# A change to a kernel

A Trainium2 kernel in raw Bass. Each change is traced through the code before it is run; then its result is given, and at the end why.

## The inputs

From the reference program:

~~~python
kernel_name = 'mk_audio_tower_d1_tok_audfeat256_r4_84e5c6'
~~~

The reference program's inputs, by name, type and shape:

~~~text
x: float32 [32, 256, 64]
L0_tok_w: float32 [64]
L0_tok_b: float32 [1]
L0_attn_Wq: float32 [64, 64]
L0_attn_bq: float32 [64]
L0_attn_Wk: float32 [64, 64]
L0_attn_bk: float32 [64]
L0_attn_Wv: float32 [64, 64]
L0_attn_bv: float32 [64]
L0_attn_Wo: float32 [64, 64]
L0_attn_bo: float32 [64]
L0_ffn_gamma: float32 [64]
L0_ffn_beta: float32 [64]
L0_ffn_Wr: float32 [64, 8]
L0_ffn_br: float32 [8]
L0_ffn_W1: float32 [8, 64, 128]
L0_ffn_b1: float32 [8, 128]
L0_ffn_W2: float32 [8, 128, 64]
L0_ffn_b2: float32 [8, 64]
~~~

## The kernel

This version passes the check below. Parts that the changes do not touch are left out, as marked.

~~~python
import concourse.bass as bass
from concourse import mybir
from concourse.alu_op_type import AluOpType as ALU
from contextlib import ExitStack
def audio_tower_kernel(
    nc: bass.Bass,
    x: bass.AP,
    tok_w: bass.AP,
    tok_b: bass.AP,
    Wq: bass.AP,
    bq: bass.AP,
    Wk: bass.AP,
    bk: bass.AP,
    Wv: bass.AP,
    bv: bass.AP,
    Wo: bass.AP,
    bo: bass.AP,
    gamma: bass.AP,
    beta: bass.AP,
    Wr: bass.AP,
    br: bass.AP,
    W1: bass.AP,
# ... lines 23 to 26 left out
):
# ... lines 28 to 31 left out
    ACT = mybir.ActivationFunctionType
    AX = mybir.AxisListType
    B, N, D = x.shape
    S = out.shape[1]
    P = 128
    T = N // P
    R = 2
    Q = S // R
    NE, HID = W1.shape[0], W1.shape[2]
    PAIRS = B // 2
    UNITS = PAIRS // 2
    TT = 2 * T
    G = 2 * R
    TU = 2 * G
    C = 2 * S
    VX = D + 2
    SCALE = float(D) ** -0.5
    EPS = 1e-5
    x_tiles = x.rearrange("b (t p) d -> p (b t) d", p=P)
    h_sorted = nc.dram_tensor("h_sorted", (B * N, D), fp32).ap()
# ... lines 52 to 54 left out
    with ctx:
        def sb(name, shape, dt=fp32):
            return ctx.enter_context(nc.sbuf_tensor(name, shape, dt))
        def sem(name):
            return ctx.enter_context(nc.semaphore(name))
        ident = sb("ident", [P, P])
        later = sb("later", [P, T * P])
        ones_bf = sb("ones_bf", [P, 1], bf16)
# ... lines 63 to 72 left out
        bqk_col = sb("bqk_col", [P, 1])
        bv_col = sb("bv_col", [D, 1])
        wqk_hi = sb("wqk_hi", [P, 2 * D], fp32r)
        wqk_lo = sb("wqk_lo", [P, 2 * D], fp32r)
        wvx_hi = sb("wvx_hi", [P, VX], fp32r)
        wvx_lo = sb("wvx_lo", [P, VX], fp32r)
# ... lines 79 to 98 left out
        X = sb("X", [P, B * T, D])
# ... lines 100 to 102 left out
        score = [sb(f"score{i}", [P, TT]) for i in range(2)]
        expneg = sb("expneg", [P, TT])
# ... lines 105 to 107 left out
        greater = sb("greater", [P, 2, (T + 1) * P], bf16)
# ... lines 109 to 120 left out
        zT = [sb(f"zT{i}", [P, C], fp32r) for i in range(2)]
        qk = [sb(f"qk{i}", [P, C]) for i in range(2)]
        k0 = [sb(f"k0_{i}", [P, C]) for i in range(2)]
# ... lines 124 to 126 left out
        E = [sb(f"E{i}", [Q, G, S]) for i in range(2)]
        den = [sb(f"den{i}", [Q, G]) for i in range(2)]
        ET = [sb(f"ET{i}", [Q, R * S]) for i in range(2)]
        OT = sb("OT", [P, S])
# ... lines 131 to 168 left out
        acc = [sb(f"acc{i}", [P, C]) for i in range(2)]
        y = sb("y", [Q, PAIRS, G, D])
        PS = [ctx.enter_context(nc.psum_tensor(f"PS{i}", [P, 512], fp32)) for i in range(8)]
        srow = PS[0]
        zT_ps = PS[1][:, 0:C]
        qk_ps = PS[2][:, 0:C]
        v_ps, csum_ps = PS[3][0:Q, 0:G * VX], PS[3][:, G * VX:G * VX + TT]
        S_ps = [PS[4], PS[5]]
        ET_ps = [PS[6], PS[7]]
        OT_ps = PS[6][:, 0:S]
        back_ps = PS[7][0:Q, 0:R * P]
# ... lines 180 to 182 left out
        aux_ps = PS[7]
        x_in = [sem(f"x_in{i}") for i in range(4)]
        cst_in, attn_in, ffn_in, w1_in = sem("cst_in"), sem("attn_in"), sem("ffn_in"), sem("w1_in")
        N_CST, N_ATTN, N_FFN, N_W1 = 3, 12, 9, 2
        pool_prep, pool_cst, pe_prep, act_prep, dve_prep = (
            sem("pool_prep"), sem("pool_cst"), sem("pe_prep"), sem("act_prep"), sem("dve_prep"))
        PRE = 6
        pre = sem("pre")
        expneg_ok, srow_ok, csum_ok = sem("expneg_ok"), sem("srow_ok"), sem("csum_ok")
        CMP, RANK = TT, 2
        cmp_ok, ranked = sem("cmp_ok"), sem("ranked")
        scattered = [sem(f"scattered{i}") for i in range(2)]
        h0_in = [sem(f"h0_in{i}") for i in range(2)]
        NRM = 4
        nrm = sem("nrm")
        hb_ok, sq_ok, rstd_ok, z_ok, zhi_ok, zlo_ok = (
            sem("hb_ok"), sem("sq_ok"), sem("rstd_ok"), sem("z_ok"), sem("zhi_ok"), sem("zlo_ok"))
        zTp_ok, zT_ok = sem("zTp_ok"), sem("zT_ok")
        qkv_ok, qk_ok, k0_ok, v_ok = sem("qkv_ok"), sem("qk_ok"), sem("k0_ok"), sem("v_ok")
        S_ok, max_ok, exp_ok = sem("S_ok"), sem("max_ok"), sem("exp_ok")
        MAX, SCL, FIN = 3, 3, 2
        scaled = sem("scaled")
        ETp_ok, ET_ok, OTp_ok, OT_ok, back_ok = (
            sem("ETp_ok"), sem("ET_ok"), sem("OTp_ok"), sem("OT_ok"), sem("back_ok"))
        h1_ok = sem("h1_ok")
        LN = 5
        ln, usq_ok, urstd_ok, uhi_ok, ulo_ok = (
            sem("ln"), sem("usq_ok"), sem("urstd_ok"), sem("uhi_ok"), sem("ulo_ok"))
        uTp_ok, uT_ok = sem("uTp_ok"), sem("uT_ok")
        lgp_ok = sem("lgp_ok")
        TOP = 23
        top, tanh_ok = sem("top"), sem("tanh_ok")
        mTp_ok, mT_ok = sem("mTp_ok"), sem("mT_ok")
        mbp_ok, mb_ok = sem("mbp_ok"), sem("mb_ok")
        hidp_ok, hid_ok, yp_ok, ye_ok, acc_ok = (
            sem("hidp_ok"), sem("hid_ok"), sem("yp_ok"), sem("ye_ok"), sem("acc_ok"))
        backB_ok, y_ok = sem("backB_ok"), sem("y_ok")
        stored = sem("stored")
        block = ctx.enter_context(nc.Block())
        def item(half, j, lag, count):
            m = half + (j - lag) // 2
            n = 2 * half + (j - lag)
            if isinstance(half, int) and not 0 <= n < count:
                return None
            return n, m, (j - lag) % 2
        A_LAG, B_LAG = 8, 3
        def run_a(eng, step):
            for s in range(A_LAG):
                step(s // 2, s % 2)
            with eng.Fori(A_LAG // 2, PAIRS // 2) as half:
                step(half, 0)
                step(half, 1)
            for s in range(PAIRS, PAIRS + A_LAG):
                step(s // 2, s % 2)
        def run_b(eng, step):
            for s in range(B_LAG + 1):
                step(s // 2, s % 2)
            with eng.Fori((B_LAG + 1) // 2, UNITS // 2) as half:
                step(half, 0)
                step(half, 1)
            for s in range(UNITS, UNITS + B_LAG):
                step(s // 2, s % 2)
        def first(n, k=1):
            return isinstance(n, int) and n < k
        @block.sync
        def _(sp):
# ... lines 249 to 260 left out
            sp.dma_start(wo_nat[:, :], Wo).then_inc(attn_in, 16)
            sp.dma_start(bqk_col[0:D, :], bq.unsqueeze(1)).then_inc(attn_in, 16)
            sp.dma_start(bqk_col[D:P, :], bk.unsqueeze(1)).then_inc(attn_in, 16)
            sp.dma_start(bv_col[:, :], bv.unsqueeze(1)).then_inc(attn_in, 16)
            sp.dma_start(vbias[:, D:D + 1], bq[0:1].partition_broadcast(Q)).then_inc(attn_in, 16)
            sp.dma_start(vbias[:, D + 1:VX], bk[0:1].partition_broadcast(Q)).then_inc(attn_in, 16)
            a, b = TT * cuts[3], TT * cuts[4]
            sp.dma_start(X[:, a:b, :], x_tiles[:, a:b, :]).then_inc(x_in[3], 16)
# ... lines 269 to 278 left out
            def step_a(half, j):
                it = item(half, j, 2, PAIRS)
                if it:
                    n, m, i = it
                    sp.wait_ge(scattered[i], 16 * TT * (m + 1))
                    sp.dma_start(H0[i][:, :, :].rearrange("p (b r) d -> p b (r d)", b=2),
                                 h_rows[:, bass.ds(2 * n, 2), :]).then_inc(h0_in[i], 16)
            run_a(sp, step_a)
            def step_b(half, j):
                it = item(half, j, 3, UNITS)
                if it:
                    n, m, i = it
                    sp.wait_ge(y_ok, n + 1)
                    sp.dma_start(out_rows[:, bass.ds(4 * n, 4), :],
                                 y[:, bass.ds(2 * n, 2), :, :].rearrange("p c (b r) d -> p (c b) (r d)", r=R))\
                        .then_inc(stored, 16)
# ... lines 295 to 297 left out
        def _(pool):
            pool.memset(ident[:, :], 0.0).then_inc(pool_prep, 1)
            pool.memset(later[:, :], 1.0).then_inc(pool_prep, 1)
            pool.memset(ones_bf[:, :], 1.0).then_inc(pool_prep, 1)
            pool.memset(neg_half[:, :], -0.5).then_inc(pool_prep, 1)
            pool.wait_ge(pool_prep, 4)
# ... lines 304 to 307 left out
            pool.iota(row_index[:, :], pattern=[[N, B], [P, T]], base=0, channel_multiplier=1,
                      allow_small_or_imprecise_dtypes=True).then_inc(pool_prep, 1)
            pool.iota(falling[:, :], pattern=[[-1, NE]], base=NE, channel_multiplier=0,
                      allow_small_or_imprecise_dtypes=True).then_inc(pool_prep, 1)
            for i in range(2):
                pool.memset(k0[i][:, :], 0.0).then_inc(pool_prep, 1)
                pool.memset(mT[i][:, :].bitcast(fp32), 0.0).then_inc(pool_prep, 1)
            pool.memset(pick[:, :, :, :], 0.0).then_inc(pool_prep, 1)
# ... lines 316 to 322 left out
            def step_a(half, j):
                send = item(half, j, 1, PAIRS)
                it = item(half, j, 3, PAIRS)
                if it:
                    n, m, i = it
                    pool.wait_ge(h0_in[i], 16 * (m + 1))
                    pool.wait_ge(pool_prep, POOL_PREP)
                    pool.tensor_tensor(H1[:, bass.ds(n, 1), :].rearrange("p a (g d) -> p (a g) d", d=D),
                                       H0[i][:, :, :], bo_bc[0:Q, None, :].to_broadcast([Q, G, D]), ALU.add)\
                        .then_inc(hb_ok, 1)
                it = item(half, j, 4, PAIRS)
                if it:
                    n, m, i = it
                    pool.wait_ge(zhi_ok, n + 1)
                    pool.tensor_tensor(zsplit[i][:, :, 1, :], z[:, :, :], zsplit[i][:, :, 0, :], ALU.subtract)\
                        .then_inc(zlo_ok, 1)
                if send:
                    pool.wait_ge(pre, PRE * (send[0] + 1))
                    pool.wait_ge(ranked, RANK * (send[0] + 1))
                    if not first(send[0], 2):
                        pool.wait_ge(hb_ok, send[0] - 1)
                it = item(half, j, 3, PAIRS)
                if it:
                    n, m, i = it
                    if not first(n):
                        pool.wait_ge(z_ok, n)
                    pool.wait_ge(nrm, NRM * (n + 1))
                    pool.tensor_tensor(rstd[:, :], hvar_eps[:, :], neg_half[:, 0:G], ALU.pow).then_inc(rstd_ok, 1)
                if send:
                    n, m, i = send
                    for t in range(TT):
                        pool.indirect_dma_start(
                            out=h_sorted[:, :],
                            out_offset=bass.IndirectOffsetOnAxis(ap=row_of[i][:, t:t + 1], axis=0),
                            in_=h[i][:, t, :], in_offset=None).then_inc(scattered[i], 16)
            run_a(pool, step_a)
            def step_b(half, j):
                nxt, main = item(half, j, 0, UNITS), item(half, j, 2, UNITS)
                for e in range(1, NE):
                    if main:
# ... lines 363 to 380 left out
        def _(act):
            act.wait_ge(pe_prep, 1)
            act.activation(wqk_hi[:, :], PS[0][:, 0:2 * D], ACT.Copy).then_inc(act_prep, 1)
            act.activation(woT[:, :], PS[1][0:D, 0:D], ACT.Copy).then_inc(act_prep, 1)
            act.wait_ge(pe_prep, 2)
            act.activation(wvx_hi[:, 0:D], PS[2][:, 0:D], ACT.Copy).then_inc(act_prep, 1)
            act.activation(wvx_hi[:, D:VX], PS[0][:, 0:D + 1:D], ACT.Copy).then_inc(act_prep, 1)
            act.activation(vbias[:, 0:D], PS[2][0:Q, D:2 * D], ACT.Copy).then_inc(act_prep, 1)
            act.wait_ge(dve_prep, 5)
            act.activation(w1_hi[:, :, :], w1_g[:, :, :], ACT.Copy).then_inc(act_prep, 1)
            act.wait_ge(pool_prep, POOL_PREP)
            act.activation(wr_split[:, 0, :], wr_g[:, :], ACT.Copy).then_inc(act_prep, 1)
            act.activation(spread[:, :, :], pick[:, :, :, :].rearrange("p e c d -> p e (c d)"), ACT.Copy)\
                .then_inc(act_prep, 1)
            def step_a(half, j):
                it = item(half, j, 5, PAIRS)
                if it:
                    n, m, i = it
                    act.wait_ge(zTp_ok, n + 1)
                    if not first(n, 2):
                        act.wait_ge(qkv_ok, n - 1)
                    act.activation(zT[i][:, :], zT_ps, ACT.Copy).then_inc(zT_ok, 1)
                it = item(half, j, 4, PAIRS)
                if it:
                    n, m, i = it
                    act.wait_ge(z_ok, n + 1)
                    if not first(n, 2):
                        act.wait_ge(zTp_ok, n - 1)
                        act.wait_ge(zlo_ok, n - 1)
                    act.activation(zsplit[i][:, :, 0, :], z[:, :, :], ACT.Copy).then_inc(zhi_ok, 1)
                it = item(half, j, 3, PAIRS)
                if it:
                    n, m, i = it
                    act.wait_ge(nrm, NRM * n + 2)
                    act.activation(sq[:, :, :], hc[:, :, :], ACT.Square, scale=D ** -0.5).then_inc(sq_ok, 1)
                it = item(half, j, 7, PAIRS)
                if it:
                    n, m, i = it
                    for b in range(2):
                        act.wait_ge(ETp_ok, 2 * n + b + 1)
                        if not first(n):
                            act.wait_ge(OTp_ok, n)
                        act.activation(ET[b][:, :], ET_ps[b][0:Q, 0:R * S], ACT.Copy).then_inc(ET_ok, 1)
                it = item(half, j, 0, PAIRS)
                if it:
                    n, m, i = it
                    act.wait_ge(pre, PRE * n + 3)
                    act.activation(expneg[:, :], score[i][:, :], ACT.Exp, scale=-1.0).then_inc(expneg_ok, 1)
                it = item(half, j, 6, PAIRS)
                if it:
                    n, m, i = it
                    act.wait_ge(max_ok, MAX * (n + 1))
                    if not first(n, 2):
                        act.wait_ge(ETp_ok, 2 * (n - 1))
                        act.wait_ge(scaled, SCL * (n - 1))
                    for g in range(G):
                        last = act.activation(E[i][:, g, :], S_ps[g // R][0:Q, (g % R) * S:(g % R + 1) * S],
                                              ACT.Exp, bias=nmax[i][:, g:g + 1], scale=SCALE,
                                              accum_out=den[i][:, g:g + 1])
                    last.then_inc(exp_ok, 1)
                it = item(half, j, 5, PAIRS)
                if it:
                    n, m, i = it
                    act.wait_ge(qkv_ok, n + 1)
                    if not first(n, 2):
                        act.wait_ge(S_ok, 2 * (n - 1))
                        act.wait_ge(k0_ok, n - 1)
                    act.activation(qk[i][:, :], qk_ps, ACT.Identity, bias=bqk_col[:, 0:1]).then_inc(qk_ok, 1)
                it = item(half, j, 7, PAIRS)
                if it:
                    n, m, i = it
                    act.wait_ge(OTp_ok, n + 1)
                    if not first(n):
                        act.wait_ge(back_ok, n)
                    act.activation(OT[:, :], OT_ps, ACT.Copy).then_inc(OT_ok, 1)
            run_a(act, step_a)
            def mix_out(it, e):
                n, m, i = it
                k = NE * n + e
                act.wait_ge(mbp_ok, k + 1)
                if not first(n) or e >= 2:
                    act.wait_ge(ye_ok, k - 1)
                act.activation(mb[e % 2][:, :], mb_ps[:, 0:C], ACT.Copy).then_inc(mb_ok, 1)
            def step_b(half, j):
                nxt, prep, main, prev = (item(half, j, lag, UNITS) for lag in range(4))
                for e in range(NE):
                    if main and e >= 1:
                        mix_out(main, e - 1)
                    if prev and e == 0:
                        mix_out(prev, NE - 1)
                    if nxt and e == 2:
                        n, m, i = nxt
                        act.wait_ge(ln, LN * n + 2)
                        act.activation(usq[:, :, :], uc[:, :, :], ACT.Square, scale=((1.0 + EPS) / D) ** 0.5)\
                            .then_inc(usq_ok, 1)
                    if main:
                        n, m, i = main
                        k = NE * n + e
                        for c in range(2):
# ... lines 480 to 482 left out
                            act.activation(hid[e % 2][c][:, :], hid_ps[e % 2][c][:, 0:C], ACT.Gelu,
                                           bias=b1_eff[:, e:e + 1]).then_inc(hid_ok, 1)
                    if prep and e < 2:
                        n, m, i = prep
                        act.wait_ge(uTp_ok, 2 * n + e + 1)
                        act.activation(uT[i][e][:, :], aux_ps[:, 0:C], ACT.Copy).then_inc(uT_ok, 1)
                    if main and e == 0:
                        n, m, i = main
                        act.wait_ge(mTp_ok, n + 1)
                        act.activation(mT[i][0:4 * NE, :], mb_ps[0:4 * NE, 0:C], ACT.Copy).then_inc(mT_ok, 1)
                    if prep and e == 5:
                        n, m, i = prep
                        act.wait_ge(top, TOP * n + 15)
                        act.activation(tanh[:, :], gap[:, :], ACT.Tanh, scale=0.5).then_inc(tanh_ok, 1)
                    if nxt and e == 6:
                        n, m, i = nxt
                        act.wait_ge(ln, LN * (n + 1))
                        if not first(n):
                            act.wait_ge(uTp_ok, 2 * n)
                        act.activation(usplit[:, :, 0, :], uz[:, :, :], ACT.Copy).then_inc(uhi_ok, 1)
            run_b(act, step_b)
        @block.tensor
        def _(pe):
# ... lines 506 to 510 left out
            pe.wait_ge(act_prep, 2)
            pe.matmul(PS[2][:, 0:D], wv_nat[:, :, :].rearrange("o c d -> o (c d)"), woT[:, :], start=True, stop=True)
            pe.matmul(PS[2][0:Q, D:2 * D], bv_col[:, 0:1].to_broadcast([D, Q]), woT[:, :],
                      start=True, stop=True).then_inc(pe_prep, 1)
            pe.wait_ge(ffn_in, 16 * N_FFN)
            pe.wait_ge(w1_in, 16 * (N_W1 + 1))
            for e in range(NE):
                pe.matmul(PS[3][:, e:e + 1], w1_raw[0:D, e, :], beta_col[:, :], start=True, stop=True)
            pe.matmul(PS[3][0:Q, 3 * NE:4 * NE], beta_col[:, 0:1].to_broadcast([D, Q]), wr_raw[0:D, :],
                      start=True, stop=True)
            pe.transpose(PS[3][:, NE:2 * NE], b1_nat[:, :], ident[0:NE, 0:NE])
            pe.transpose(PS[3][:, 2 * NE:3 * NE], b2_nat[:, :], ident[0:NE, 0:NE]).then_inc(pe_prep, 1)
            pe.wait_ge(act_prep, 5)
            pe.wait_ge(dve_prep, DVE_PREP_PSUM)
            def step_a(half, j):
                it = item(half, j, 6, PAIRS)
                if it:
                    n, m, i = it
                    pe.wait_ge(qk_ok, n + 1)
                    pe.wait_ge(k0_ok, n + 1)
                    if not first(n):
                        pe.wait_ge(exp_ok, n)
                    for b in range(2):
                        for qt in range(R):
                            c0 = b * S + qt * Q
                            last = pe.matmul(S_ps[b][0:Q, qt * S:(qt + 1) * S], qk[i][:, c0:c0 + Q],
                                             k0[i][:, b * S:(b + 1) * S], start=True, stop=True)
                        last.then_inc(S_ok, 1)
                beats, project = item(half, j, 1, PAIRS), item(half, j, 5, PAIRS)
                if beats:
                    n, m, i = beats
                    pe.wait_ge(cmp_ok, CMP * (n + 1))
                    v_before = item(half, j, 6, PAIRS)
                    if v_before:
                        pe.wait_ge(v_ok, v_before[0] + 1)
                    for b in range(2):
                        for t in range(T):
                            col = csum_ps[:, T * b + t:T * b + t + 1]
                            for a in range(t + 1):
                                c0 = a * T * P + (t - a) * P
                                last = pe.matmul(col, greater[:, b, c0:c0 + P], ones_bf[:, :],
                                                 start=(a == 0), stop=(a == t))
                    last.then_inc(csum_ok, 1)
                if project:
                    n, m, i = project
                    pe.wait_ge(zlo_ok, n + 1)
                    if not first(n):
                        pe.wait_ge(zT_ok, n)
                    for g in range(G):
                        last = pe.transpose(zT_ps[:, g * Q:(g + 1) * Q],
                                            zsplit[i][:, g, :, :].rearrange("p c d -> p (c d)").bitcast(fp32),
                                            ident[0:Q, 0:Q])
                    last.then_inc(zTp_ok, 1)
                it = item(half, j, 7, PAIRS)
                if it:
                    n, m, i = it
                    pe.wait_ge(exp_ok, n + 1)
                    if not first(n):
                        pe.wait_ge(OT_ok, n)
                    for b in range(2):
                        if b == 1 and not first(n):
                            pe.wait_ge(h1_ok, FIN * (n - 1) + 1)
                        for kt in range(R):
                            for qt in range(R):
                                last = pe.transpose(ET_ps[b][0:Q, kt * S + qt * Q:kt * S + (qt + 1) * Q],
                                                    E[i][:, R * b + qt, kt * Q:(kt + 1) * Q], ident[0:Q, 0:Q])
                        last.then_inc(ETp_ok, 1)
                if project:
                    n, m, i = project
                    pe.wait_ge(zT_ok, n + 1)
                    if not first(n):
                        pe.wait_ge(qk_ok, n)
                        pe.wait_ge(v_ok, n)
                    if beats:
                        pe.wait_ge(ranked, RANK * beats[0] + 1)
                    pe.matmul(qk_ps, wqk_hi[:, :], zT[i][:, :], start=True, stop=False)
                    pe.matmul(qk_ps, wqk_lo[:, :], zT[i][:, :], start=False, stop=True)
                    for g in range(G):
                        for w in (wvx_hi, wvx_lo):
                            last = pe.matmul(v_ps[:, g * VX:(g + 1) * VX], zT[i][:, g * Q:(g + 1) * Q], w[:, :],
                                             start=(w is wvx_hi), stop=(w is wvx_lo))
                    last.then_inc(qkv_ok, 1)
                it = item(half, j, 7, PAIRS)
                if it:
                    n, m, i = it
                    pe.wait_ge(v_ok, n + 1)
                    for b in range(2):
                        pe.wait_ge(ET_ok, 2 * n + b + 1)
                        for kt in range(R):
                            last = pe.matmul(OT_ps[b * D:(b + 1) * D, :], v[i][:, R * b + kt, 0:D],
                                             ET[b][:, kt * S:(kt + 1) * S], start=(kt == 0), stop=(kt == R - 1))
                    last.then_inc(OTp_ok, 1)
                it = item(half, j, 0, PAIRS)
                if it:
                    n, m, i = it
                    pe.wait_ge(pre, PRE * n + 3)
                    if not first(n):
                        pe.wait_ge(cmp_ok, CMP * n)
                    for t in range(TT):
                        last = pe.transpose(srow[:, t * P:(t + 1) * P],
                                            score[i][:, t:t + 1].to_broadcast([P, P]), ident[:, :])
                    last.then_inc(srow_ok, 1)
                it = item(half, j, 7, PAIRS)
                if it:
                    n, m, i = it
                    pe.wait_ge(OT_ok, n + 1)
                    pe.wait_ge(ET_ok, 2 * (n + 1))
                    for r in range(R):
                        last = pe.transpose(back_ps[:, r * P:(r + 1) * P], OT[:, r * Q:(r + 1) * Q], ident[:, :])
                    last.then_inc(back_ok, 1)
            run_a(pe, step_a)
            pe.wait_ge(h1_ok, FIN * PAIRS)
            pe.wait_ge(act_prep, ACT_PREP)
            pe.wait_ge(dve_prep, DVE_PREP)
            def step_b(half, j):
                prep, main, prev = (item(half, j, lag, UNITS) for lag in range(1, 4))
                for e in range(NE):
                    late, f = (main, e - 1) if e else (prev, NE - 1)
                    if late:
# ... lines 630 to 633 left out
                        if not first(n) or f:
                            pe.wait_ge(mb_ok, k)
                        pe.matmul(mb_ps[:, 0:C], spread[:, f, :], mT[i][:, :], start=True, stop=True)\
                            .then_inc(mbp_ok, 1)
                    if main:
# ... lines 639 to 642 left out
                        for w in (w1_hi, w1_lo):
                            for c in range(2):
                                last = pe.matmul(hid_ps[e % 2][c][:, 0:C], w[:, e, :], uT[i][c][:, :],
                                                 start=(w is w1_hi), stop=(w is w1_lo))
                                if w is w1_lo:
                                    last.then_inc(hidp_ok, 1)
# ... lines 649 to 707 left out
        def _(dve):
            dve.wait_ge(act_prep, 5)
            dve.tensor_tensor(wqk_lo[:, :], PS[0][:, 0:2 * D], wqk_hi[:, :], ALU.subtract).then_inc(dve_prep, 1)
            dve.tensor_tensor(wvx_lo[:, 0:D], PS[2][:, 0:D], wvx_hi[:, 0:D], ALU.subtract).then_inc(dve_prep, 1)
            dve.tensor_tensor(wvx_lo[:, D:VX], PS[0][:, 0:D + 1:D], wvx_hi[:, D:VX], ALU.subtract)\
                .then_inc(dve_prep, 1)
# ... lines 714 to 727 left out
            dve.wait_ge(cst_in, 16 * N_CST)
            def score_products(n, m, i):
                if isinstance(n, int) and n < 3:
                    dve.wait_ge(x_in[n], 16)
                elif isinstance(n, int) and n == 3:
                    dve.wait_ge(x_in[3], 16)
                dve.tensor_tensor(xw[:, :].rearrange("p (t d) -> p t d", d=D), X[:, bass.ds(TT * n, TT), :],
                                  w_bc[:, None, :].to_broadcast([P, TT, D]), ALU.mult).then_inc(pre, 1)
            def score_sum(n, m, i):
                dve.wait_ge(pre, PRE * n + 1)
                dve.tensor_reduce(ssum[:, :], xw[:, :].rearrange("p (t d) -> p t d", d=D), AX.X, ALU.add)\
                    .then_inc(pre, 1)
            def score_bias(n, m, i):
                dve.wait_ge(pre, PRE * n + 2)
                dve.tensor_scalar(score[i][:, :], ssum[:, :], b_col[:, 0:1], None, ALU.add).then_inc(pre, 1)
            def gate_one_plus(n, m, i):
                dve.wait_ge(expneg_ok, n + 1)
                dve.tensor_scalar(gate1[:, :], expneg[:, :], 1.0, None, ALU.add).then_inc(pre, 1)
            def gate_value(n, m, i):
                dve.wait_ge(pre, PRE * n + 4)
                dve.reciprocal(gate[:, :], gate1[:, :]).then_inc(pre, 1)
            def gated(n, m, i):
                dve.wait_ge(pre, PRE * n + 5)
                if not first(n, 2):
                    dve.wait_ge(scattered[i], 16 * TT * m)
                dve.tensor_tensor(h[i][:, :, :], X[:, bass.ds(TT * n, TT), :],
                                  gate[:, :, None].to_broadcast([P, TT, D]), ALU.mult).then_inc(pre, 1)
            def compare(n, m, i):
                dve.wait_ge(srow_ok, n + 1)
                if not first(n):
                    dve.wait_ge(csum_ok, n)
                    dve.wait_ge(ranked, RANK * n)
                for b in range(2):
                    for t in range(T):
                        c0, w = t * T * P, (T - t) * P
                        g = T * b + t
                        dve.scalar_tensor_tensor(
                            out=greater[:, b, c0:c0 + w], in0=srow[:, (g * P):(T * b + T) * P],
                            scalar=score[i][:, g:g + 1], in1=later[:, 0:w], op0=ALU.is_gt, op1=ALU.mult,
                            accum_out=rowsum[:, g:g + 1]).then_inc(cmp_ok, 1)
            def rank_less_index(n, m, i):
                dve.wait_ge(csum_ok, n + 1)
                dve.wait_ge(cmp_ok, CMP * (n + 1))
                dve.tensor_tensor(ahead[:, :], rowsum[:, :], csum_ps, ALU.subtract).then_inc(ranked, 1)
            def rank_row(n, m, i):
                dve.wait_ge(ranked, RANK * n + 1)
                if not first(n, 2):
                    dve.wait_ge(scattered[i], 16 * TT * m)
                dve.tensor_tensor(row_of[i][:, :], ahead[:, :], row_index[:, bass.ds(TT * n, TT)], ALU.add)\
                    .then_inc(ranked, 1)
            def norm_sum(n, m, i):
                dve.wait_ge(h0_in[i], 16 * (m + 1))
                dve.tensor_reduce(hsum[:, :], H0[i][:, :, :], AX.X, ALU.add).then_inc(nrm, 1)
            def norm_center(n, m, i):
                dve.wait_ge(nrm, NRM * n + 1)
                dve.scalar_tensor_tensor(out=hc[:, :, :], in0=hsum[:, :, None].to_broadcast([Q, G, D]),
                                         scalar=1.0 / D, in1=H0[i][:, :, :], op0=ALU.mult, op1=ALU.subtract)\
                    .then_inc(nrm, 1)
            def norm_var(n, m, i):
                dve.wait_ge(sq_ok, n + 1)
                dve.tensor_reduce(hvar[:, :], sq[:, :, :], AX.X, ALU.add).then_inc(nrm, 1)
            def norm_var_eps(n, m, i):
                dve.wait_ge(nrm, NRM * n + 3)
                dve.tensor_scalar(hvar_eps[:, :], hvar[:, :], EPS, None, ALU.add).then_inc(nrm, 1)
            def norm_z(n, m, i):
                dve.wait_ge(rstd_ok, n + 1)
                if not first(n):
                    dve.wait_ge(zlo_ok, n)
                dve.scalar_tensor_tensor(out=z[:, :, :], in0=hc[:, :, :], scalar=-1.0,
                                         in1=rstd[:, :, None].to_broadcast([Q, G, D]), op0=ALU.mult, op1=ALU.mult)\
                    .then_inc(z_ok, 1)
            def values(n, m, i):
                dve.wait_ge(qkv_ok, n + 1)
                if not first(n, 2):
                    dve.wait_ge(OTp_ok, n - 1)
                dve.tensor_tensor(v[i][:, :, :], v_ps.rearrange("p (g c) -> p g c", g=G),
                                  vbias[:, None, :].to_broadcast([Q, G, VX]), ALU.add).then_inc(v_ok, 1)
            def keys(n, m, i):
                dve.wait_ge(qk_ok, n + 1)
                if not first(n, 2):
                    dve.wait_ge(S_ok, 2 * (n - 1))
                dve.tensor_copy(k0[i][0:D, :], qk[i][D:P, :]).then_inc(k0_ok, 1)
            def row_max(n, m, i, b):
                dve.wait_ge(S_ok, 2 * n + b + 1)
                dve.tensor_reduce(smax[:, R * b:R * (b + 1)],
                                  S_ps[b][0:Q, 0:R * S].rearrange("p (r s) -> p r s", r=R), AX.X, ALU.max)\
                    .then_inc(max_ok, 1)
            def row_max_0(n, m, i):
                row_max(n, m, i, 0)
            def row_max_1(n, m, i):
                row_max(n, m, i, 1)
            def minus_max(n, m, i):
                dve.wait_ge(max_ok, MAX * n + 2)
                if not first(n, 2):
                    dve.wait_ge(exp_ok, n - 1)
                dve.tensor_scalar(nmax[i][:, :], smax[:, :], -SCALE, None, ALU.mult).then_inc(max_ok, 1)
            def one_over_den(n, m, i):
                dve.wait_ge(exp_ok, n + 1)
                dve.reciprocal(rden[:, :], den[i][:, :]).then_inc(scaled, 1)
            def mask_q(n, m, i):
                dve.wait_ge(scaled, SCL * n + 1)
                dve.wait_ge(v_ok, n + 1)
                dve.scalar_tensor_tensor(out=rden_q[:, :], in0=v[i][:, :, D], scalar=0.0, in1=rden[:, :],
                                         op0=ALU.not_equal, op1=ALU.mult).then_inc(scaled, 1)
            def mask_k(n, m, i):
                dve.wait_ge(scaled, SCL * n + 2)
                dve.scalar_tensor_tensor(out=rden_qk[i][:, :], in0=v[i][:, :, D + 1], scalar=0.0, in1=rden_q[:, :],
                                         op0=ALU.not_equal, op1=ALU.mult).then_inc(scaled, 1)
            def attention(n, m, i):
                dve.wait_ge(scaled, SCL * (n + 1))
                dve.wait_ge(back_ok, n + 1)
                for b in range(2):
                    last = dve.tensor_tensor(
                        attn[:, b, :, :], back_ps.rearrange("p (r b d) -> p b r d", r=R, b=2)[:, b, :, :],
                        rden_qk[i][:, R * b:R * (b + 1), None].to_broadcast([Q, R, D]), ALU.mult)
                last.then_inc(h1_ok, 1)
            def residual(n, m, i):
                dve.wait_ge(hb_ok, n + 1)
                dve.wait_ge(h1_ok, FIN * n + 1)
                H1n = H1[:, bass.ds(n, 1), :].rearrange("p a f -> p (a f)")
                dve.tensor_tensor(H1n, attn[:, :, :, :].rearrange("p b r d -> p (b r d)"), H1n, ALU.add)\
                    .then_inc(h1_ok, 1)
            def step_a(half, j):
                for stage, lag in (
                        (attention, 8), (norm_z, 4), (compare, 1), (residual, 8),
                        (score_products, 0), (norm_sum, 3), (score_sum, 0), (norm_center, 3),
                        (score_bias, 0), (one_over_den, 7), (row_max_0, 6), (rank_less_index, 1), (mask_q, 7),
                        (row_max_1, 6), (rank_row, 1), (mask_k, 7), (minus_max, 6), (gate_one_plus, 0),
                        (norm_var, 3), (gate_value, 0), (norm_var_eps, 3), (gated, 0), (keys, 5), (values, 5)):
                    it = item(half, j, lag, PAIRS)
                    if it:
                        stage(*it)
            dve.wait_ge(pool_prep, POOL_PREP)
            run_a(dve, step_a)
            def norm(it, part):
                n, m, i = it
                rows = H1[:, bass.ds(2 * n, 2), :].rearrange("p c (g d) -> p (c g) d", d=D)
                if part == 0:
                    dve.tensor_reduce(usum[:, :], rows, AX.X, ALU.add).then_inc(ln, 1)
                    dve.wait_ge(ln, LN * n + 1)
                    dve.scalar_tensor_tensor(out=uc[:, :, :], in0=usum[:, :, None].to_broadcast([Q, TU, D]),
# ... lines 869 to 882 left out
            def largest(done, src, top_, is_, pr_, pm_):
                dve.tensor_reduce(top_[:, :], src[:, :, :], AX.X, ALU.max).then_inc(top, 1)
                dve.wait_ge(top, done + 1)
                dve.tensor_tensor(is_[:, :, :], src[:, :, :], top_[:, :, None].to_broadcast([Q, TU, NE]),
                                  ALU.is_equal).then_inc(top, 1)
                dve.wait_ge(top, done + 2)
                dve.tensor_tensor(pr_[:, :, :], is_[:, :, :], falling[:, None, :].to_broadcast([Q, TU, NE]),
                                  ALU.mult).then_inc(top, 1)
                dve.wait_ge(top, done + 3)
                dve.tensor_reduce(pm_[:, :], pr_[:, :, :], AX.X, ALU.max).then_inc(top, 1)
            def route(it, part):
                n, m, i = it
                def bc(a):
                    return a[:, :, None].to_broadcast([Q, TU, NE])
                def flat(a):
                    return a[:, :, :].rearrange("p g e -> p (g e)")
# ... lines 899 to 982 left out
POOL_PREP = 8 + 4 + 1 + 2
ACT_PREP = 8
DVE_PREP_PSUM = 9
DVE_PREP = 11
_INS = ['x', 'L0_tok_w', 'L0_tok_b', 'L0_attn_Wq', 'L0_attn_bq', 'L0_attn_Wk', 'L0_attn_bk', 'L0_attn_Wv',
        'L0_attn_bv', 'L0_attn_Wo', 'L0_attn_bo', 'L0_ffn_gamma', 'L0_ffn_beta', 'L0_ffn_Wr', 'L0_ffn_br',
        'L0_ffn_W1', 'L0_ffn_b1', 'L0_ffn_W2', 'L0_ffn_b2']
KEPT = 0.8
def kernel(**inputs):
# ... lines 992 to 997 left out
    for name in _INS:
        a = _np.ascontiguousarray(inputs[name])
        arrays[f"in_{name}"] = a
        args.append(nc.dram_tensor(f"in_{name}", a.shape, _mybir.dt.from_np(a.dtype), kind="ExternalInput").ap())
    b, n, d = inputs['x'].shape
    args.append(nc.dram_tensor("out_0", (b, max(1, int(n * KEPT)), d), _mybir.dt.float32, kind="ExternalOutput").ap())
# ... lines 1004 to 1007 left out
~~~

## The check

Each version is built for the chip and then run in the instruction-level simulator with its race detector on. The run must end, and the outputs must be finite and agree with the reference within bounds. A version can fail by a data race, a semaphore race, a deadlock, NaN or inf, wrong values, a read of memory that it has not written, or a refusal by the build. The simulator fills memory that was never written with NaN and refuses most reads of bytes that still belong to an earlier tile.

## Change 1, to the kernel above

~~~diff
--- before.py
+++ after.py
@@ -198,7 +198,7 @@
         hb_ok, sq_ok, rstd_ok, z_ok, zhi_ok, zlo_ok = (
             sem("hb_ok"), sem("sq_ok"), sem("rstd_ok"), sem("z_ok"), sem("zhi_ok"), sem("zlo_ok"))
         zTp_ok, zT_ok = sem("zTp_ok"), sem("zT_ok")
-        qkv_ok, qk_ok, k0_ok, v_ok = sem("qkv_ok"), sem("qk_ok"), sem("k0_ok"), sem("v_ok")
+        qkp_ok, vp_ok, qk_ok, k0_ok, v_ok = sem("qkp_ok"), sem("vp_ok"), sem("qk_ok"), sem("k0_ok"), sem("v_ok")
         S_ok, max_ok, exp_ok = sem("S_ok"), sem("max_ok"), sem("exp_ok")
         MAX, SCL, FIN = 3, 3, 2
         scaled = sem("scaled")
@@ -398,8 +398,16 @@
                     n, m, i = it
                     act.wait_ge(zTp_ok, n + 1)
                     if not first(n, 2):
-                        act.wait_ge(qkv_ok, n - 1)
+                        act.wait_ge(vp_ok, n - 1)
                     act.activation(zT[i][:, :], zT_ps, ACT.Copy).then_inc(zT_ok, 1)
+                it = item(half, j, 7, PAIRS)
+                if it:
+                    n, m, i = it
+                    for b in range(2):
+                        act.wait_ge(ETp_ok, 2 * n + b + 1)
+                        if not first(n):
+                            act.wait_ge(OTp_ok, n)
+                        act.activation(ET[b][:, :], ET_ps[b][0:Q, 0:R * S], ACT.Copy).then_inc(ET_ok, 1)
                 it = item(half, j, 4, PAIRS)
                 if it:
                     n, m, i = it
@@ -408,24 +416,19 @@
                         act.wait_ge(zTp_ok, n - 1)
                         act.wait_ge(zlo_ok, n - 1)
                     act.activation(zsplit[i][:, :, 0, :], z[:, :, :], ACT.Copy).then_inc(zhi_ok, 1)
+                it = item(half, j, 5, PAIRS)
+                if it:
+                    n, m, i = it
+                    act.wait_ge(qkp_ok, n + 1)
+                    if not first(n, 2):
+                        act.wait_ge(S_ok, 2 * (n - 1))
+                    act.activation(qk[i][:, :], qk_ps, ACT.Identity, bias=bqk_col[:, 0:1]).then_inc(qk_ok, 1)
+                    act.activation(k0[i][0:D, :], qk_ps[D:P, :], ACT.Identity, bias=bqk_col[D:P, 0:1]).then_inc(k0_ok, 1)
                 it = item(half, j, 3, PAIRS)
                 if it:
                     n, m, i = it
                     act.wait_ge(nrm, NRM * n + 2)
                     act.activation(sq[:, :, :], hc[:, :, :], ACT.Square, scale=D ** -0.5).then_inc(sq_ok, 1)
-                it = item(half, j, 7, PAIRS)
-                if it:
-                    n, m, i = it
-                    for b in range(2):
-                        act.wait_ge(ETp_ok, 2 * n + b + 1)
-                        if not first(n):
-                            act.wait_ge(OTp_ok, n)
-                        act.activation(ET[b][:, :], ET_ps[b][0:Q, 0:R * S], ACT.Copy).then_inc(ET_ok, 1)
-                it = item(half, j, 0, PAIRS)
-                if it:
-                    n, m, i = it
-                    act.wait_ge(pre, PRE * n + 3)
-                    act.activation(expneg[:, :], score[i][:, :], ACT.Exp, scale=-1.0).then_inc(expneg_ok, 1)
                 it = item(half, j, 6, PAIRS)
                 if it:
                     n, m, i = it
@@ -438,14 +441,6 @@
                                               ACT.Exp, bias=nmax[i][:, g:g + 1], scale=SCALE,
                                               accum_out=den[i][:, g:g + 1])
                     last.then_inc(exp_ok, 1)
-                it = item(half, j, 5, PAIRS)
-                if it:
-                    n, m, i = it
-                    act.wait_ge(qkv_ok, n + 1)
-                    if not first(n, 2):
-                        act.wait_ge(S_ok, 2 * (n - 1))
-                        act.wait_ge(k0_ok, n - 1)
-                    act.activation(qk[i][:, :], qk_ps, ACT.Identity, bias=bqk_col[:, 0:1]).then_inc(qk_ok, 1)
                 it = item(half, j, 7, PAIRS)
                 if it:
                     n, m, i = it
@@ -453,6 +448,11 @@
                     if not first(n):
                         act.wait_ge(back_ok, n)
                     act.activation(OT[:, :], OT_ps, ACT.Copy).then_inc(OT_ok, 1)
+                it = item(half, j, 0, PAIRS)
+                if it:
+                    n, m, i = it
+                    act.wait_ge(pre, PRE * n + 3)
+                    act.activation(expneg[:, :], score[i][:, :], ACT.Exp, scale=-1.0).then_inc(expneg_ok, 1)
             run_a(act, step_a)
             def mix_out(it, e):
                 n, m, i = it
@@ -523,34 +523,7 @@
             pe.wait_ge(act_prep, 5)
             pe.wait_ge(dve_prep, DVE_PREP_PSUM)
             def step_a(half, j):
-                it = item(half, j, 6, PAIRS)
-                if it:
-                    n, m, i = it
-                    pe.wait_ge(qk_ok, n + 1)
-                    pe.wait_ge(k0_ok, n + 1)
-                    if not first(n):
-                        pe.wait_ge(exp_ok, n)
-                    for b in range(2):
-                        for qt in range(R):
-                            c0 = b * S + qt * Q
-                            last = pe.matmul(S_ps[b][0:Q, qt * S:(qt + 1) * S], qk[i][:, c0:c0 + Q],
-                                             k0[i][:, b * S:(b + 1) * S], start=True, stop=True)
-                        last.then_inc(S_ok, 1)
-                beats, project = item(half, j, 1, PAIRS), item(half, j, 5, PAIRS)
-                if beats:
-                    n, m, i = beats
-                    pe.wait_ge(cmp_ok, CMP * (n + 1))
-                    v_before = item(half, j, 6, PAIRS)
-                    if v_before:
-                        pe.wait_ge(v_ok, v_before[0] + 1)
-                    for b in range(2):
-                        for t in range(T):
-                            col = csum_ps[:, T * b + t:T * b + t + 1]
-                            for a in range(t + 1):
-                                c0 = a * T * P + (t - a) * P
-                                last = pe.matmul(col, greater[:, b, c0:c0 + P], ones_bf[:, :],
-                                                 start=(a == 0), stop=(a == t))
-                    last.then_inc(csum_ok, 1)
+                beats, project, before = (item(half, j, lag, PAIRS) for lag in (1, 5, 6))
                 if project:
                     n, m, i = project
                     pe.wait_ge(zlo_ok, n + 1)
@@ -575,21 +548,25 @@
                                 last = pe.transpose(ET_ps[b][0:Q, kt * S + qt * Q:kt * S + (qt + 1) * Q],
                                                     E[i][:, R * b + qt, kt * Q:(kt + 1) * Q], ident[0:Q, 0:Q])
                         last.then_inc(ETp_ok, 1)
+                if before:
+                    n, m, i = before
+                    pe.wait_ge(qk_ok, n + 1)
+                    pe.wait_ge(k0_ok, n + 1)
+                    if not first(n):
+                        pe.wait_ge(exp_ok, n)
+                    for b in range(2):
+                        for qt in range(R):
+                            c0 = b * S + qt * Q
+                            last = pe.matmul(S_ps[b][0:Q, qt * S:(qt + 1) * S], qk[i][:, c0:c0 + Q],
+                                             k0[i][:, b * S:(b + 1) * S], start=True, stop=True)
+                        last.then_inc(S_ok, 1)
                 if project:
                     n, m, i = project
                     pe.wait_ge(zT_ok, n + 1)
                     if not first(n):
-                        pe.wait_ge(qk_ok, n)
-                        pe.wait_ge(v_ok, n)
-                    if beats:
-                        pe.wait_ge(ranked, RANK * beats[0] + 1)
+                        pe.wait_ge(k0_ok, n)
                     pe.matmul(qk_ps, wqk_hi[:, :], zT[i][:, :], start=True, stop=False)
-                    pe.matmul(qk_ps, wqk_lo[:, :], zT[i][:, :], start=False, stop=True)
-                    for g in range(G):
-                        for w in (wvx_hi, wvx_lo):
-                            last = pe.matmul(v_ps[:, g * VX:(g + 1) * VX], zT[i][:, g * Q:(g + 1) * Q], w[:, :],
-                                             start=(w is wvx_hi), stop=(w is wvx_lo))
-                    last.then_inc(qkv_ok, 1)
+                    pe.matmul(qk_ps, wqk_lo[:, :], zT[i][:, :], start=False, stop=True).then_inc(qkp_ok, 1)
                 it = item(half, j, 7, PAIRS)
                 if it:
                     n, m, i = it
@@ -600,6 +577,30 @@
                             last = pe.matmul(OT_ps[b * D:(b + 1) * D, :], v[i][:, R * b + kt, 0:D],
                                              ET[b][:, kt * S:(kt + 1) * S], start=(kt == 0), stop=(kt == R - 1))
                     last.then_inc(OTp_ok, 1)
+                if beats:
+                    n, m, i = beats
+                    pe.wait_ge(cmp_ok, CMP * (n + 1))
+                    if before:
+                        pe.wait_ge(v_ok, before[0] + 1)
+                    for b in range(2):
+                        for t in range(T):
+                            col = csum_ps[:, T * b + t:T * b + t + 1]
+                            for a in range(t + 1):
+                                c0 = a * T * P + (t - a) * P
+                                last = pe.matmul(col, greater[:, b, c0:c0 + P], ones_bf[:, :],
+                                                 start=(a == 0), stop=(a == t))
+                    last.then_inc(csum_ok, 1)
+                if project:
+                    n, m, i = project
+                    if not first(n):
+                        pe.wait_ge(v_ok, n)
+                    if beats:
+                        pe.wait_ge(ranked, RANK * beats[0] + 1)
+                    for g in range(G):
+                        for w in (wvx_hi, wvx_lo):
+                            last = pe.matmul(v_ps[:, g * VX:(g + 1) * VX], zT[i][:, g * Q:(g + 1) * Q], w[:, :],
+                                             start=(w is wvx_hi), stop=(w is wvx_lo))
+                    last.then_inc(vp_ok, 1)
                 it = item(half, j, 0, PAIRS)
                 if it:
                     n, m, i = it
@@ -797,16 +798,12 @@
                                          in1=rstd[:, :, None].to_broadcast([Q, G, D]), op0=ALU.mult, op1=ALU.mult)\
                     .then_inc(z_ok, 1)
             def values(n, m, i):
-                dve.wait_ge(qkv_ok, n + 1)
+                dve.wait_ge(vp_ok, n + 1)
                 if not first(n, 2):
                     dve.wait_ge(OTp_ok, n - 1)
+                    dve.wait_ge(scaled, SCL * (n - 1))
                 dve.tensor_tensor(v[i][:, :, :], v_ps.rearrange("p (g c) -> p g c", g=G),
                                   vbias[:, None, :].to_broadcast([Q, G, VX]), ALU.add).then_inc(v_ok, 1)
-            def keys(n, m, i):
-                dve.wait_ge(qk_ok, n + 1)
-                if not first(n, 2):
-                    dve.wait_ge(S_ok, 2 * (n - 1))
-                dve.tensor_copy(k0[i][0:D, :], qk[i][D:P, :]).then_inc(k0_ok, 1)
             def row_max(n, m, i, b):
                 dve.wait_ge(S_ok, 2 * n + b + 1)
                 dve.tensor_reduce(smax[:, R * b:R * (b + 1)],
@@ -849,11 +846,11 @@
                     .then_inc(h1_ok, 1)
             def step_a(half, j):
                 for stage, lag in (
-                        (attention, 8), (norm_z, 4), (compare, 1), (residual, 8),
-                        (score_products, 0), (norm_sum, 3), (score_sum, 0), (norm_center, 3),
-                        (score_bias, 0), (one_over_den, 7), (row_max_0, 6), (rank_less_index, 1), (mask_q, 7),
-                        (row_max_1, 6), (rank_row, 1), (mask_k, 7), (minus_max, 6), (gate_one_plus, 0),
-                        (norm_var, 3), (gate_value, 0), (norm_var_eps, 3), (gated, 0), (keys, 5), (values, 5)):
+                        (attention, 8), (norm_z, 4), (compare, 1), (row_max_0, 6), (row_max_1, 6),
+                        (norm_sum, 3), (minus_max, 6), (norm_center, 3), (score_products, 0),
+                        (rank_less_index, 1), (score_sum, 0), (rank_row, 1), (score_bias, 0),
+                        (one_over_den, 7), (norm_var, 3), (mask_q, 7), (residual, 8), (norm_var_eps, 3),
+                        (mask_k, 7), (gate_one_plus, 0), (values, 5), (gate_value, 0), (gated, 0)):
                     it = item(half, j, lag, PAIRS)
                     if it:
                         stage(*it)
~~~

### Trace

1. The diff in order:
 - Semaphores: `qkv_ok` becomes `qkp_ok` and `vp_ok`.
 - ACT: the zT copy waits on `vp_ok`; the ET copy moves up; the qk block moves up and gains a second activation, PS[2] rows D:P into `k0[i][0:D]`, which increments `k0_ok`; `expneg` moves last.
 - PE: the S matmuls move after the E transposes; the qk matmuls (PS[2]) split from the v matmuls (PS[3]); csum (PS[3]) moves after OT; the waits are redistributed.
 - DVE: `values` waits on `vp_ok` and adds a `scaled` wait; `keys` is removed; the stage list is reordered.

2. New names. `qkp_ok` is incremented once per pair on the closing qk matmul, and `vp_ok` once on the last v matmul. Every printed use of `qkv_ok` is replaced (ACT zT, ACT qk, DVE `values`). Left-out lines could hold another use; nothing printed shows one. `before` has lag 6, the same as the old `v_before`.

3. The new activation's operands. The two halves of `bqk_col` show that P = 2D, so D is 64. Input is PS[2] partitions 64..127, bias is `bqk_col[D:P, 0:1]` on those same partitions, and output is fp32 SBUF partitions 0..63. ScalarE reads PSUM and takes a [P,1] bias. The removed DVE copy moved 64..127 to 0..63 as well. The value is the same x + bias that `keys` copied from `qk[i][D:P]`.

4. Are rows D:P of `k0` zero before S reads them, and is the memset ordered before ACT's write? Pool's memset increments `pool_prep`. The old writer, DVE, waited on it before `run_a`. ACT has `act.wait_ge(pool_prep, POOL_PREP)` in its preparation, ahead of `run_a`. PE reaches k0 through `k0_ok`, which follows that wait. The zero rows are therefore in place.

5. WAR on `qk[i]` and `k0[i]`. Their writes for n ≥ 2 wait `S_ok >= 2*(n-1)`, so both S halves of pairs 0..n-2 are done. For n=2 that is 2, pair 0, same slot. The dropped `k0_ok >= n-1` wait protected DVE's read of qk[i]; that reader is gone.

6. PS[2] reuse. The qk matmul for n waits `k0_ok >= n`, raised by the second of two ACT reads of pair n-1. The Trainium skill's PSUM page describes ScalarE's queue as strict FIFO, so the qk read came before it. Also, S for pair n-1 sits just ahead on PE in the same step and waits `qk_ok >= n` explicitly. Both readers are covered.

7. PS[3] is shared by v and csum; the bank-collision rule of the PSUM page applies between PE and DVE. At step 6, csum pair 5 waits `cmp_ok >= 6*CMP` and `v_ok >= 1`, so `values` of pair 0 has left the bank. `compare` of pair 5 waited `ranked >= 10`, so the previous csum was read. The v matmul of pair 1 then waits `v_ok >= 1` and `ranked >= 11`, meaning `rank_less_index` of pair 5 is finished. At step PAIRS+1 `beats` is None, and the previous step's v already waited for the final rank read. Could csum's `start=True` clear bits in an open v group? Each group closes before the other's matmuls begin in program order, so none is open.

8. zT[i]: its reader list is the qk and v matmuls; v is later on PE, and MATMULs complete in program order per the TensorE page. ACT's `vp_ok >= n-1` thus covers both readers of pair n-2.

9. PS[6] and PS[7]. E transposes still wait `OT_ok >= n` and, for b=1, `h1_ok >= FIN*(n-1)+1`. DVE's increments stay attention, residual, attention, residual; for n=1 the value 1 means attention of pair 0. Attention remains DVE's first stage. ET copies precede OT matmuls by `ET_ok`, and the back transposes wait `ET_ok >= 2*(n+1)`. The moves do not alter those conditions.

10. Deadlock: a middle step, in engine order. PE: zT transpose, E transpose, S, qk, OT, csum, v, srow, back. ACT: zT, ET, zsplit, qk/k0, sq, exp, OT, expneg.
 - PE's zT transpose needs the previous step's `zlo_ok`; E needs attention, whose `scaled` and `back_ok` are from the previous step; S needs the previous step's `k0_ok` and `exp_ok`; qk needs ACT's first item.
 - ACT zsplit needs `norm_z`, DVE's second stage, which needs only last step's `rstd_ok` and `zlo_ok`.
 - DVE `compare` needs last step's srow and csum; `row_max` needs S; `norm_sum` needs the lag-2 load.
 - ACT sq needs `norm_center`; exp needs `minus_max`. Both precede any DVE wait on csum.
 - `rank_less_index` needs csum, which needs OT, which needs the ET copies: no DVE stage later than attention lies on that path.
 - `norm_var` needs sq, behind ACT qk, behind PE's qk: all reachable.
 - `gate_one_plus` needs expneg, behind exp and the OT copy; OT is already issued by PE and `score_bias` is earlier on DVE.
 - `values` needs v, which needs `rank_less_index`, earlier on DVE.
 No cycle appears.

11. Pool and SP. Pool's zlo needs zhi; its send waits need `rank_row` this step and `gated` of the previous step; `rstd` needs `norm_var_eps`. `gated` waits for scatters of pair n-2, issued in the previous step. None of these waits on a later item of its own chain.

12. Counter order inside DVE. `pre`: products, sum, bias, gate1, value, gated, still six in order. `nrm`: sum, center, var, var_eps. `max_ok`: 0, 1, minus. `scaled`: den, q, k. `ranked`: two. Each wait offset (for example `MAX*n+2`) still matches its producer.

13. RAW on DVE: the VectorE page warns that program order does not protect one. `minus_max` waits on `max_ok`, `mask_q`/`mask_k` on `scaled`, `residual` on `h1_ok`, `norm_center` on `nrm`, `rank_row` on `ranked`. All remain explicit.

14. Single buffers after reordering. `hc`: `norm_z` (lag 4) still precedes `norm_center` (lag 3), with `norm_sum`'s `nrm` wait between them. `attn`: residual moved late; is the next attention ordered behind it? `mask_k` follows residual in the same step, and the next attention waits for that `scaled` count. `smax`: `row_max` waits on S, which waited on exp, which waited on `minus_max`. `expneg`: the new write waits `PRE*n+3`, after all of pair n-1.

15. The added `scaled >= SCL*(n-1)` in `values`: for n=2 it asks 3, pair 0, lag 7 while values is lag 5. `mask_k` stands before `values` in the list, so the count arrives. The dynamic loop starts at pair 3 for lag 5 and pair 1 for lag 7, so a missing `first` branch does no harm. In the last steps the producers have already run.

16. Weighing. No fault is established. The riskiest new access is ACT's read of `qk_ps[D:P, :]` into `k0`, closed by PE's `k0_ok >= n` before the next qk matmul and by `S_ok` for the k0 slot. Residual doubt rests on the builder's view of the partition-shifted activation and on left-out lines. The forecast is a pass.

Verdict before the run: it passes the check (chance of passing: 88 in 100).

### Result

The version passed the check.

## Why change 1 passed

A near version failed with a data race:

~~~text
RaceCondition: Single-core race (core 0)
WRITE(v0) without proper synchronization with prior op READ(v0) which is DVE instruction #133, but this WRITE is only synchronized with DVE instructions through #131.
Prior Instruction I-3733 : DVE TensorScalarPtr wait:S[scaled]>=2 out=[dt.float32@rden_qk0_set:[[4, 102], [1, 4]]] in=[dt.float32@v0_set+65:[[264, 102], [66, 4]], 0, dt.float32@rden_q_set:[[4, 102], [1, 4]]] op0=AluOpType.not_equal reverse0=False op1=AluOpType.mult reverse1=False apply_transpose=False is_tensor_scalar_addr=False is_scalar_tensor_tensor=True is_tensor_tensor_scan=False negate_second_output=False  update:S[scaled]++1
[cut]
~~~

From that version to this one:

~~~diff
--- before.py
+++ after.py
@@ -802,4 +802,5 @@
                 if not first(n, 2):
                     dve.wait_ge(OTp_ok, n - 1)
+                    dve.wait_ge(scaled, SCL * (n - 1))
                 dve.tensor_tensor(v[i][:, :, :], v_ps.rearrange("p (g c) -> p g c", g=G),
                                   vbias[:, None, :].to_broadcast([Q, G, VX]), ALU.add).then_inc(v_ok, 1)
~~~

It holds on the slot reuse of `v[i]`. `mask_k` reads `v[i][:, :, D + 1]` of pair n-2 at lag 7, and `values` overwrites that slot for pair n at lag 5, in the same step.

Before the change, `minus_max` stood after `mask_k`; ACT's exp waited for it, and ACT's qk activation behind exp fed the `qk_ok` wait in `keys`, just ahead of `values`. While the lag-0 stages ran, `gate_value` also waited for `gate_one_plus`, which followed `mask_k`.

The change undoes both: `minus_max` precedes `mask_k`, `keys` is gone, ACT's qk block precedes exp, and `gate_value` follows `values`. `vp_ok` reaches back only to earlier DVE stages, and `OTp_ok` covers PE's reads of `v`.

`dve.wait_ge(scaled, SCL * (n - 1))` restores the order; for n=2 it asks 3, which is pair 0's `mask_k`. The near version lacks only this line. Its message names the read, `v0_set+65` (D + 1) with `wait:S[scaled]>=2`, DVE #133, and a write to v0 ordered only through #131: likely `mask_q`, which `mask_k` itself waits for. The write is likely `values` of pair 2.

The deciding rule, from the message, is that queue order alone does not order a DVE write behind an earlier DVE read.

The trace in hindsight. The forecast was right. One sentence of step 10 is too wide: "Both precede any DVE wait on csum" holds only for this step's csum, since `compare`, which stands ahead of `norm_center` and `minus_max`, waits for the last step's `csum_ok`; the absence of a cycle is unaffected. The trace is incomplete, though: step 15 tests `scaled >= SCL*(n-1)` only for whether the count arrives, never for what it protects. Step 13 covers DVE reads after writes, and step 14 lists `hc`, `attn`, `smax` and `expneg` but not `v[i]`, whose write after `mask_k`'s read was the exposed spot. Step 16 names ACT's read of `qk_ps[D:P, :]` into `k0` as the riskiest access, and the waits it cites for it do hold.

The deadlock walk in steps 10 and 11 and the PS[3] numbers in step 7 (1, 10, 11) recount correctly. The pass settles, for the build and simulator, step 16's doubt about the partition-shifted activation and the doubt in steps 2 and 16 about left-out lines; a chip run is not run.

To carry over. When DVE stages are reordered or one with waits is removed, list each double-buffered tile that a DVE stage reads and a later DVE stage overwrites, and find the wait that covers that read's own increment; the earlier order may have rested on a chain through another stage or engine.
